# A change to a kernel

A Trainium2 kernel in Tile for eight cores. Each change is traced through the code before it is run; then its result is given, and at the end why.

## The reference

~~~python
import numpy as np
import jax
import jax.numpy as jnp
def _softmax(x, axis=-1):
    return jax.nn.softmax(x, axis=axis)
def _gelu(x):
    return jax.nn.gelu(x, approximate=True)
def _silu(x):
    return jax.nn.silu(x)
def _sigmoid(x):
    return jax.nn.sigmoid(x)
def _layernorm(x, axis=-1, eps=1e-05):
    m = jnp.mean(x, axis=axis, keepdims=True)
    v = jnp.var(x, axis=axis, keepdims=True)
    return (x - m) / jnp.sqrt(v + eps)
def _scatter_add(tgt, idx, src, axis=0):
    return tgt.at[idx].add(src)
def _segment_sum(src, seg, n):
    return jax.ops.segment_sum(src, seg, n)
kernel_name = 'mk_seq_postln_d1_jaxref_r2_00dda2'
def setup_float32(seed: int=0):
    np.random.seed(seed)
    _w = jnp.asarray
    def _L0_attn_setup():
        import jax, jax.numpy as jnp
        import numpy as np
        HEADS = 16
        NUM_LANDMARKS = 64
        PINV_ITERS = 6
        D_MODEL = 512
        def _moore_penrose_pinv(x, num_iters):
            m = x.shape[-1]
            I = jnp.eye(m, dtype=x.dtype)
            V = x
            for _ in range(num_iters):
                KV = x @ V
                V = 0.25 * V @ (13.0 * I - KV @ (15.0 * I - KV @ (7.0 * I - KV)))
            return V
        key = jax.random.key(0)
        k1, k2, k3 = jax.random.split(key, 3)
        b, n, d = (4, 2048, D_MODEL)
        hidden_states = jax.random.normal(k1, (b, n, d), dtype=jnp.float32)
        Wqkv = jax.random.normal(k2, (d, 3 * d), dtype=jnp.float32) * 0.02
        bqkv = jnp.zeros((3 * d,), dtype=jnp.float32)
        Wout = jax.random.normal(k3, (d, d), dtype=jnp.float32) * 0.02
        bout = jnp.zeros((d,), dtype=jnp.float32)
        return {'hidden_states': hidden_states, 'Wqkv': Wqkv, 'bqkv': bqkv, 'Wout': Wout, 'bout': bout}
    _L0_attn_in = _L0_attn_setup()
    def _L0_ffn_setup():
        import jax, jax.numpy as jnp
        import numpy as np
        INT8_MAX = 127.0
        def _absmax_scale(x, axes):
            amax = jnp.max(jnp.abs(x), axis=axes, keepdims=True)
            return jnp.maximum(amax, 1e-12) / INT8_MAX
        key = jax.random.key(0)
        k1, k2 = jax.random.split(key)
        lhs = jax.random.normal(k1, (4, 4096, 512), dtype=jnp.float32)
        rhs = jax.random.normal(k2, (512, 512), dtype=jnp.float32)
        return {'lhs': lhs, 'rhs': rhs}
    _L0_ffn_in = _L0_ffn_setup()
    _d = {'L0_attn_hidden_states': _L0_attn_in['hidden_states'], 'L0_attn_Wqkv': _L0_attn_in['Wqkv'], 'L0_attn_bqkv': _L0_attn_in['bqkv'], 'L0_attn_Wout': _L0_attn_in['Wout'], 'L0_attn_bout': _L0_attn_in['bout'], 'L0_ffn_rhs': _L0_ffn_in['rhs']}
    _x0 = _d['L0_attn_hidden_states']
    _d['L0_attn_hidden_states'] = jax.random.normal(jax.random.fold_in(jax.random.key(0), 1), (8, 2048, 512), dtype=_x0.dtype)
    del _x0
    return _d
def reference_float32(L0_attn_hidden_states, L0_attn_Wqkv, L0_attn_bqkv, L0_attn_Wout, L0_attn_bout, L0_ffn_rhs):
    def _L0_attn_ref(hidden_states, Wqkv, bqkv, Wout, bout):
        import jax, jax.numpy as jnp
        import numpy as np
        HEADS = 16
        NUM_LANDMARKS = 64
        PINV_ITERS = 6
        D_MODEL = 512
        def _moore_penrose_pinv(x, num_iters):
            m = x.shape[-1]
            I = jnp.eye(m, dtype=x.dtype)
            V = x
            for _ in range(num_iters):
                KV = x @ V
                V = 0.25 * V @ (13.0 * I - KV @ (15.0 * I - KV @ (7.0 * I - KV)))
            return V
        b, n, d = hidden_states.shape
        h, m = (HEADS, NUM_LANDMARKS)
        dh = d // h
        scale = 1.0 / np.sqrt(dh).astype(np.float32)
        l = n // m
        qkv = hidden_states @ Wqkv + bqkv
        q, k, v = jnp.split(qkv, 3, axis=-1)
        def to_heads(t):
            return t.reshape(b, n, h, dh).transpose(0, 2, 1, 3)
        q, k, v = (to_heads(q), to_heads(k), to_heads(v))
        q = q * scale
        q_l = q.reshape(b, h, m, l, dh).mean(axis=3)
        k_l = k.reshape(b, h, m, l, dh).mean(axis=3)
        sim1 = jnp.einsum('bhid,bhjd->bhij', q, k_l)
        sim2 = jnp.einsum('bhid,bhjd->bhij', q_l, k_l)
        sim3 = jnp.einsum('bhid,bhjd->bhij', q_l, k)
        attn1 = jax.nn.softmax(sim1, axis=-1)
        attn2 = jax.nn.softmax(sim2, axis=-1)
        attn3 = jax.nn.softmax(sim3, axis=-1)
        attn2_inv = _moore_penrose_pinv(attn2, PINV_ITERS)
        out = attn1 @ (attn2_inv @ (attn3 @ v))
        out = out.transpose(0, 2, 1, 3).reshape(b, n, d)
        out = out @ Wout + bout
        return out
    def _L0_ffn_ref(lhs, rhs):
        import jax, jax.numpy as jnp
        import numpy as np
        INT8_MAX = 127.0
        def _absmax_scale(x, axes):
            amax = jnp.max(jnp.abs(x), axis=axes, keepdims=True)
            return jnp.maximum(amax, 1e-12) / INT8_MAX
        lhs_scale = _absmax_scale(lhs, (2,))
        rhs_scale = _absmax_scale(rhs, (0,))
        q_lhs = jnp.clip(jnp.round(lhs / lhs_scale), -INT8_MAX, INT8_MAX).astype(jnp.int8)
        q_rhs = jnp.clip(jnp.round(rhs / rhs_scale), -INT8_MAX, INT8_MAX).astype(jnp.int8)
        acc = jax.lax.dot_general(q_lhs, q_rhs, (((2,), (0,)), ((), ())), preferred_element_type=jnp.int32)
        return acc.astype(jnp.float32) * lhs_scale * rhs_scale
    x = L0_attn_hidden_states
    x = _layernorm(x + _L0_attn_ref(x, L0_attn_Wqkv, L0_attn_bqkv, L0_attn_Wout, L0_attn_bout), axis=-1)
    x = _layernorm(x + _L0_ffn_ref(x, L0_ffn_rhs), axis=-1)
    return x
_drawn_inputs = setup_float32
def setup_float32(seed=0):
    import zlib
    import numpy as np
    out = dict(_drawn_inputs(seed))
    spreads = {'L0_attn_bqkv': (0.0, 0.1), 'L0_attn_bout': (0.0, 0.278)}
    factors = {'L0_attn_Wqkv': 6.864}
    for name, (base, spread) in spreads.items():
        noise = np.random.default_rng([zlib.crc32(name.encode()), seed]).standard_normal(out[name].shape)
        drawn = base * np.exp(spread * noise) if base else spread * noise
        out[name] = jnp.asarray(drawn.astype(out[name].dtype))
    for name, factor in factors.items():
        out[name] = (out[name] * factor).astype(out[name].dtype)
    return out
def setup_inputs():
    return {k: jnp.asarray(v).astype(jnp.bfloat16) for k, v in setup_float32(0).items()}
def reference(**inputs):
    out = reference_float32(**{k: v.astype(jnp.float32) for k, v in inputs.items()})
    return jax.tree.map(lambda v: v.astype(jnp.bfloat16), out)
~~~

## The kernel

This version passes the check below.

~~~python
import numpy as np
import concourse.bass as bass
import concourse.tile as tile
from concourse import mybir
from concourse.libnrt import (
    PhysicalAddress,
    get_dma_mask_from_physical,
    logical_to_physical_core_id,
)
F32 = mybir.dt.float32
BF = mybir.dt.bfloat16
I32 = mybir.dt.int32
F16 = mybir.dt.float16
ALU = mybir.AluOpType
ACTF = mybir.ActivationFunctionType
AX = mybir.AxisListType
D = 512
NT = 16
NG = 4
H = 16
EPS = 1e-5
SCALE = float(1.0 / np.sqrt(np.float32(32.0)))
MAGIC = 12582912.0
CHUNKS = [2] * 4 + [1] * 8
NS = 16
R_MIN, R_MAX = 1e-30, 1e25
C_MIN, C_MAX = 1e-3, 3e4
FLOOR = 1e-12 * float(np.sqrt(EPS))
PERIOD = 4.427
SLOT = {
    "S0": 65.930,
    "S1": 67.589,
    "E0": 67.499,
    "E1": 69.505,
    "A0": 70.286,
    "A1": 71.407,
    "N0": 71.897,
    "N1": 72.597,
    "TA": 74.833,
    "OT": 75.637,
    "Y": 78.397,
    "B1": 79.971,
    "XN": 81.011,
    "AM": 82.320,
    "SR": 83.500,
    "Q": 85.009,
    "T6": 87.952,
    "TQ": 82.974,
    "QE": 83.920,
    "U": 86.361,
    "B2": 87.718,
    "L2": 89.104,
    "X2": 89.241,
    "SB": 89.260,
    "F": 90.311,
}
SECOND = ("TQ", "QE", "U", "B2", "L2", "X2", "SB", "F")
BACK = [2.885, 2.481, 2.981, 2.873, 2.516, 3.435, 3.638, 3.749, 4.041, 4.32, 4.071, 4.868, 5.413, 4.895, 5.546, 4.936]
FRONT = [-0.47, 0.329, -0.149, 0.515, 0.475, 0.136, 0.695, 0.454, 0.93, 1.022, 1.51, 1.571, 2.096, 2.355, 2.539, 2.407]
ORDER = [
    (t, n)
    for _, t, n in sorted(
        (t * PERIOD + c + (BACK[t] if n in SECOND else FRONT[t]), t, n) for t in range(NT) for n, c in SLOT.items()
    )
]
def input_shard_spec():
    return {"L0_attn_hidden_states": (("core_a", "core_b", "hbm"), None, None)}
def _consts():
    c = np.zeros((128, 128 + 64 + 4), np.float32)
    c[:, :128] = np.eye(128)
    c[:64, 128:192] = np.eye(64)
    c[64:, 128:192] = np.eye(64)
    for j in range(4):
        c[32 * j : 32 * j + 32, 192 + j] = 1.0 / 32
    return c
def kernel(tc, ins, outs):
    nc = tc.nc
    out = outs[0]
    table = nc.inline_tensor(_consts(), name="ctab")
    mine = nc.dram_tensor("mine", [2048, D], BF)
    landing_safe = nc.dram_tensor("landing_safe", [8, 2048, D], BF)
    with tc.sbuf_pool(name="per", bufs=1) as per:
        P = {}
        def keep(name, shape, dt):
            if name not in P:
                P[name] = per.tile(shape, dt, name=name)
            return P[name]
        nc.scalar.preload_act_table_set("natural_log_exp_and_others")
        nidh = per.tile([128, 128], F16, name="nidh")
        ones_b = per.tile([128, 1], BF, name="ones_b")
        m1536 = per.tile([128, 1], F32, name="m1536")
        nc.gpsimd.memset(ones_b[:], 1.0)
        nc.gpsimd.memset(m1536[:], -1536.0)
        ctab = per.tile([128, 196], F32, name="ctab_sb")
        nc.sync.dma_start(ctab[:], table[:])
        st_i = ctab[:, 128:192]
        idb = per.tile([128, 128], BF, name="idb")
        idh = per.tile([128, 128], F16, name="idh")
        pool_m = per.tile([128, 4], BF, name="pool_m")
        nc.vector.tensor_copy(idb[:], ctab[:, 0:128])
        nc.vector.tensor_copy(pool_m[:], ctab[:, 192:196])
        nc.vector.tensor_copy(idh[:], ctab[:, 0:128])
        nc.vector.tensor_scalar(nidh[:], ctab[:, 0:128], -1.0, None, op0=ALU.mult)
        flags = per.tile([1, 8, 1], I32, name="flags")
        unsafe = per.tile([1, 1], I32, name="unsafe")
        cx = Layer(tc, ins, out, keep, idb, idh, pool_m, st_i, nidh, m1536)
        cx.phase_a(safe=False)
        with (
            tc.sbuf_pool(name="land", bufs=1, reuse_waits="tile") as lp,
            tc.sbuf_pool(name="wb", bufs=3, reuse_waits="tile") as wk,
            tc.psum_pool(name="psB", bufs=1, reuse_waits="tile") as ps,
        ):
            land = [lp.tile([128, 7, n, D], BF, name="land%d" % i) for i, n in enumerate(CHUNKS)]
            nsem = len(CHUNKS)
            with tc.collective(replica_groups=[list(range(8))], shared_outs=[l_[:] for l_ in land] + [flags[:]], sems=nsem + 1) as cc:
                def store(ci, t0, n, ot):
                    dst = lambda r: out[r, 128 * t0 : 128 * (t0 + n), :].rearrange("(j p) d -> p j d", p=128)
                    for arm in tc.SwitchCoreId([mybir.EngineType.Pool, mybir.EngineType.SP], n=512):
                        r = arm.logical % 8
                        if r == 0:
                            nc.sync.dma_start(dst(0), ot[:])
                            cc.wait_entry_barrier(synchronizes=[land[ci][:]])
                            tot = 0
                            for s in range(1, 8):
                                ps_ = logical_to_physical_core_id(arm.logical + s, arm.node_id_4, trn_type="TRN2")
                                tot += bin(get_dma_mask_from_physical(ps_, arm.pa.phys)).count("1")
                            cc.wait_inc(cc.sems[ci], tot, acquire=[land[ci][:]])
                            for j in range(n):
                                nc.sync.dma_start(
                                    out[1:8, 128 * (t0 + j) : 128 * (t0 + j + 1), :].rearrange("s p d -> p s d"), land[ci][:, :, j, :]
                                )
                        else:
                            dphys = logical_to_physical_core_id(arm.logical - r, arm.node_id_4, trn_type="TRN2")
                            pa = PhysicalAddress.from_phys(dphys, node_id=arm.node_id_4)
                            cc.remote_dma(
                                land[ci][:, r - 1], ot[:], remote_sem=cc.sems[ci], pid=pa.pnc, routing_id=pa.rid,
                                dma_engine_mask=get_dma_mask_from_physical(arm.pa.phys, dphys),
                            )
                def check(psum_tile):
                    rall = P["rall"]
                    amx = P["amx"]
                    ext = wk.tile([128, 8], F32, name="ext", bufs=1)
                    bad = wk.tile([128, 1], BF, name="bad", bufs=1)
                    flag = wk.tile([1, 1], I32, name="flag", bufs=1)
                    for k, (src, lo, hi) in enumerate(((rall, R_MIN, R_MAX), (amx, C_MIN, C_MAX))):
                        e = ext[:, 4 * k : 4 * k + 4]
                        nc.vector.tensor_reduce(e[:, 0:1], src[:], axis=AX.X, op=ALU.min)
                        nc.vector.tensor_reduce(e[:, 1:2], src[:], axis=AX.X, op=ALU.max)
                        nc.vector.tensor_scalar(e[:, 2:3], e[:, 0:1], lo, None, op0=ALU.is_lt)
                        nc.vector.tensor_scalar(e[:, 3:4], e[:, 1:2], hi, None, op0=ALU.is_gt)
                        nc.vector.tensor_tensor(e[:, 0:1], e[:, 2:3], e[:, 3:4], op=ALU.add)
                    nc.vector.tensor_tensor(bad[:], ext[:, 0:1], ext[:, 4:5], op=ALU.add)
                    pf = psum_tile()
                    nc.tensor.matmul(pf, lhsT=bad[:], rhs=ones_b[:], start=True, stop=True, skip_group_check=True)
                    nc.vector.tensor_copy(flag[:], pf)
                    cc.remote_dma_broadcast_einops(flags[:], flag[:], remote_sem=cc.sems[nsem], repeat="R p f -> S p R f")
                def verdict():
                    cc.wait_inc(cc.sems[nsem], 16, acquire=[flags[:]])
                    nc.vector.tensor_reduce(unsafe[:], flags[:].rearrange("p r f -> p (r f)"), axis=AX.X, op=ALU.max)
                cx.phase_b(wk, ps, False, CHUNKS, store, check)
                verdict()
        again = nc.values_load(unsafe[0:1, 0:1], skip_runtime_bounds_check_because="compared with zero only")
        with tc.If(again > 0):
            cx.phase_a(safe=True)
            with tc.sbuf_pool(name="wc", bufs=3) as wk, tc.psum_pool(name="psC", bufs=1) as ps:
                def hold(ci, t0, n, ot):
                    nc.sync.dma_start(mine[128 * t0 : 128 * (t0 + n), :].rearrange("(j p) d -> p j d", p=128), ot[:])
                cx.phase_b(wk, ps, True, CHUNKS, hold, None)
            with tc.collective(replica_groups=[list(range(8))], shared_outs=[landing_safe[:]], sems=1) as cs:
                cs.remote_dma_broadcast_einops(landing_safe[:], mine[:], remote_sem=cs.sems[0], repeat="R t d -> S R t d")
                cs.wait_inc(cs.sems[0], 16, acquire=[landing_safe[:]])
            nc.sync.dma_start(out[:, :, :], landing_safe[:])
class Layer:
    def __init__(self, tc, ins, out, keep, idb, idh, pool_m, st_i, nidh, m1536):
        self.tc, self.nc, self.ins, self.out, self.keep = tc, tc.nc, ins, out, keep
        self.idb, self.idh, self.pool_m, self.st_i, self.nidh, self.m1536 = idb, idh, pool_m, st_i, nidh, m1536
    def phase_a(self, safe):
        tc = self.tc
        tag = "s" if safe else "f"
        with (
            tc.sbuf_pool(name="pa" + tag, bufs=1) as pa,
            tc.sbuf_pool(name="wa" + tag, bufs=3) as wk,
            tc.psum_pool(name="psA" + tag, bufs=1) as psA,
        ):
            self._phase_a(safe, pa, wk, psA)
    def _phase_a(self, safe, pa, wk, psA):
        nc, keep, idb, idh, pool_m, st_i = self.nc, self.keep, self.idb, self.idh, self.pool_m, self.st_i
        ins = self.ins
        x_in = ins["L0_attn_hidden_states"]
        wqkv, bqkv = ins["L0_attn_Wqkv"], ins["L0_attn_bqkv"]
        wout, bout, rhs_in = ins["L0_attn_Wout"], ins["L0_attn_bout"], ins["L0_ffn_rhs"]
        def pP(shape, dt=F32):
            return psA.tile(shape, dt, name="pp", tag="pp", bufs=2)
        def pV(shape, dt=F32):
            return psA.tile(shape, dt, name="pv", tag="pv", bufs=2)
        x_nat = keep("x_nat", [128, NT, D], BF)
        xv = x_in[0].rearrange("(t p) d -> p t d", p=128)
        w_sb = pa.tile([128, 4, 3 * D], BF, name="w_sb")
        wv_ = wqkv[:].rearrange("(c p) n -> p c n", p=128)
        for i in range(8):
            nc.sync.dma_start(x_nat[:, 2 * i : 2 * i + 2, :], xv[:, 2 * i : 2 * i + 2, :])
        nc.sync.dma_start(w_sb[:, :, D : 2 * D], wv_[:, :, D : 2 * D])
        nc.sync.dma_start(w_sb[:, :, 0:D], wv_[:, :, 0:D])
        nc.sync.dma_start(w_sb[:, :, 2 * D :], wv_[:, :, 2 * D :])
        bias_bf = pa.tile([128, 12], BF, name="bias_bf")
        bv_bf = pa.tile([128, D], BF, name="bv_bf")
        bo_bf = pa.tile([128, D], BF, name="bo_bf")
        with nc.allow_non_contiguous_dma(reason="small bias load"):
            nc.gpsimd.dma_start(bias_bf[:], bqkv[:].rearrange("(c p) -> p c", p=128))
        nc.gpsimd.dma_start(bv_bf[:], bqkv[2 * D : 3 * D].partition_broadcast(128))
        nc.gpsimd.dma_start(bo_bf[:], bout[:].partition_broadcast(128))
        wo_sb = keep("wo_sb", [128, 4, D], BF)
        r_sb = pa.tile([128, 4, D], BF, name="r_sb")
        nc.sync.dma_start(r_sb[:], rhs_in[:].rearrange("(c p) n -> p c n", p=128))
        nc.sync.dma_start(wo_sb[:], wout[:].rearrange("(c p) n -> p c n", p=128))
        biasf = pa.tile([128, 12], F32, name="biasf")
        nc.vector.tensor_copy(biasf[:], bias_bf[:])
        QL = pa.tile([128, 4, 256], F16, name="QL")
        KL = keep("KL", [128, 4, 256], F16)
        nc.gpsimd.memset(QL[:], 0.0)
        nc.gpsimd.memset(KL[:], 0.0)
        BX = pa.tile([128, 8, 128], F16, name="BX")
        BVT = pa.tile([128, 8, 128], F16, name="BVT")
        BAT = pa.tile([128, 8, 128], F16, name="BAT")
        BT5 = pa.tile([128, 8, 128], F16, name="BT5")
        for b_ in (BX, BVT, BAT, BT5):
            nc.gpsimd.memset(b_[:], 0.0)
        M2 = keep("M2", [128, 8, 66], BF)
        nc.gpsimd.memset(M2[:], 0.0)
        nc.gpsimd.memset(M2[0:64, :, 64:65], 1.0)
        nc.gpsimd.memset(M2[64:128, :, 65:66], 1.0)
        v_ext = pa.tile([128, NT, 8, 65], BF, name="v_ext")
        nc.gpsimd.memset(v_ext[:, :, :, 64:65], 1.0)
        rall = keep("rall", [128, NT * NS + 8], F32)
        keep("amx", [128, NT], F32)
        xT = pa.tile([128, 4, 2048], BF, name="xT")
        xbT = pa.tile([128, 4, 64], F16, name="xbT")
        pb = pV([128, 4, 64])
        for t2 in range(NT // 2):
            pt = pP([128, 4, 256], BF)
            for j in range(2):
                t = 2 * t2 + j
                for c in range(4):
                    nc.tensor.transpose(pt[:, c, j * 128 : j * 128 + 128], x_nat[:, t, c * 128 : c * 128 + 128], idb[:])
                for c in range(4):
                    nc.tensor.matmul(
                        pb[:, c, 4 * t : 4 * t + 4], lhsT=x_nat[:, t, c * 128 : c * 128 + 128], rhs=pool_m[:],
                        start=True, stop=True, skip_group_check=True,
                    )
            if t2 % 2 == 0:
                nc.vector.tensor_copy(xT[:, :, t2 * 256 : t2 * 256 + 256], pt[:])
            else:
                nc.scalar.copy(xT[:, :, t2 * 256 : t2 * 256 + 256], pt[:])
        nc.vector.tensor_copy(xbT[:], pb[:])
        klT = pa.tile([128, 4, 64], F16, name="klT")
        for which, BDt in ((0, QL), (1, KL)):
            pl = pV([128, 4, 64])
            for dc in range(4):
                for c in range(4):
                    nc.tensor.matmul(
                        pl[:, dc, :], lhsT=w_sb[:, c, which * D + dc * 128 : which * D + dc * 128 + 128],
                        rhs=xbT[:, c, :], start=(c == 0), stop=(c == 3), skip_group_check=True,
                    )
            tmp = klT if which == 1 else wk.tile([128, 4, 64], F16, name="ltmp", bufs=1)
            nc.vector.tensor_tensor(
                tmp[:], pl[:], biasf[:, 4 * which : 4 * which + 4].unsqueeze(2).to_broadcast([128, 4, 64]), op=ALU.add
            )
            for r in range(4):
                nc.vector.tensor_copy(BDt[32 * r : 32 * r + 32, :, 64 * r : 64 * r + 64], tmp[32 * r : 32 * r + 32, :, :])
        SX = pa.tile([128, 8, 64], F16, name="SX")
        SVT = pa.tile([128, 8, 64], F16, name="SVT")
        p2 = pV([128, 8, 64])
        for pr in range(8):
            dc, hh = pr // 2, pr % 2
            nc.tensor.matmul(p2[:, pr, :], lhsT=QL[:, dc, hh * 128 : hh * 128 + 128], rhs=klT[:, dc, :],
                             start=True, stop=True, skip_group_check=True)
        mx2 = pa.tile([128, 8], F32, name="mx2")
        e2 = pa.tile([128, 8, 64], F32, name="e2")
        s2 = pa.tile([128, 8], F32, name="s2")
        nc.vector.tensor_reduce(mx2[:], p2[:], axis=AX.X, op=ALU.max)
        nc.vector.tensor_tensor(e2[:], p2[:], mx2[:].unsqueeze(2).to_broadcast([128, 8, 64]), op=ALU.subtract)
        nc.scalar.activation(e2[:], e2[:], ACTF.Exp, scale=SCALE)
        nc.vector.tensor_reduce(s2[:], e2[:], axis=AX.X, op=ALU.add)
        nc.vector.reciprocal(s2[:], s2[:])
        nc.vector.tensor_tensor(SX[:], e2[:], s2[:].unsqueeze(2).to_broadcast([128, 8, 64]), op=ALU.mult)
        halves = [(z, slice(64 * z, 64 * z + 64)) for z in (0, 1)]
        for z, sl in halves:
            nc.vector.tensor_copy(BX[sl, :, 64 * z : 64 * z + 64], SX[sl])
        pX = pV([128, 8, 128], F16)
        for pr in range(8):
            nc.tensor.transpose(pX[:, pr, :], BX[:, pr, :], idh[:])
        nc.vector.tensor_copy(BVT[:], pX[:])
        for z, sl in halves:
            nc.vector.tensor_copy(SVT[sl], pX[sl, :, 64 * z : 64 * z + 64])
        def bdmm(lhs, rhs):
            p = pV([128, 8, 64])
            for pr in range(8):
                nc.tensor.matmul(p[:, pr, :], lhsT=lhs[:, pr, :], rhs=rhs[:, pr, :], start=True, stop=True, skip_group_check=True)
            return p
        def ident_times(val, name):
            tl = pa.tile([128, 64], F16, name=name)
            nc.vector.tensor_scalar(tl[:], st_i, val, None, op0=ALU.mult)
            return tl
        i7, i15, i13 = ident_times(7.0, "i7"), ident_times(15.0, "i15"), ident_times(13.0, "i13")
        bc8 = lambda a: a.unsqueeze(1).to_broadcast([a.shape[0], 8, 64])
        S3 = pa.tile([128, 8, 64], F16, name="S3")
        S7 = pa.tile([128, 8, 64], F16, name="S7")
        for it in range(6):
            pAT = bdmm(BX, SVT)
            pA = bdmm(BVT, SX)
            nc.vector.tensor_tensor(S7[:], bc8(i7[:]), pA[:], op=ALU.subtract)
            for z, sl in halves:
                nc.scalar.copy(BAT[sl, :, 64 * z : 64 * z + 64], pAT[sl])
            pT2 = bdmm(BAT, S7)
            nc.vector.tensor_tensor(S3[:], bc8(i15[:]), pT2[:], op=ALU.subtract)
            pT4 = bdmm(BAT, S3)
            for z, sl in halves:
                nc.vector.tensor_tensor(BT5[sl, :, 64 * z : 64 * z + 64], bc8(i13[sl]), pT4[sl], op=ALU.subtract)
            pW = bdmm(BT5, SVT)
            if it < 5:
                nc.scalar.mul(SVT[:], pW[:], 0.25)
            for z, sl in halves:
                nc.vector.tensor_scalar(BVT[sl, :, 64 * z : 64 * z + 64], pW[sl], 0.25, None, op0=ALU.mult)
        kT = pa.tile([128, 4, 2048], BF, name="kT")
        qT = keep("qT", [128, 4, 2048], BF)
        wdq = keep("wdq", [128, 4, D], BF)
        rT = pa.tile([128, 4, D], BF, name="rT")
        ram = pa.tile([128, 4], F32, name="ram")
        rsc = pa.tile([128, 4], F32, name="rsc")
        rinv = pa.tile([128, 4], F32, name="rinv")
        def quant_in():
            for nn in range(4):
                pt = pP([128, 4, 128], BF)
                for c in range(4):
                    nc.tensor.transpose(pt[:, c, :], r_sb[:, c, nn * 128 : nn * 128 + 128], idb[:])
                nc.vector.tensor_copy(rT[:, nn, :], pt[:].rearrange("p a b -> p (a b)"))
                nc.vector.tensor_reduce(ram[:, nn : nn + 1], rT[:, nn, :], axis=AX.X, op=ALU.max, apply_absolute_value=True)
            nc.vector.tensor_scalar(rsc[:], ram[:], 1e-12, 1.0 / 127.0, op0=ALU.max, op1=ALU.mult)
            nc.vector.reciprocal(rinv[:], rsc[:])
            nc.vector.tensor_scalar(rsc[:], rsc[:], -1.0, None, op0=ALU.mult)
            for nn in range(4):
                rq = wk.tile([128, D], F32, name="rq", bufs=2)
                nc.vector.tensor_scalar(rq[:], rT[:, nn, :], rinv[:, nn : nn + 1], MAGIC, op0=ALU.mult, op1=ALU.add)
                nc.vector.tensor_scalar(rT[:, nn, :], rq[:], MAGIC, rsc[:, nn : nn + 1], op0=ALU.subtract, op1=ALU.mult)
        def quant_out():
            for c in range(4):
                pt = pP([128, 4, 128], BF)
                for nn in range(4):
                    nc.tensor.transpose(pt[:, nn, :], rT[:, nn, c * 128 : c * 128 + 128], idb[:])
                nc.vector.tensor_copy(wdq[:, c, :], pt[:].rearrange("p a b -> p (a b)"))
        def proj_T(dst, base, g):
            for dc in range(4):
                p = pP([128, 512])
                for c in range(4):
                    nc.tensor.matmul(p[:], lhsT=w_sb[:, c, base + dc * 128 : base + dc * 128 + 128],
                                     rhs=xT[:, c, g * 512 : g * 512 + 512], start=(c == 0), stop=(c == 3))
                bcol = biasf[:, base // 128 + dc : base // 128 + dc + 1]
                nc.scalar.activation(dst[:, dc, g * 512 : g * 512 + 512], p[:], ACTF.Identity, bias=bcol, scale=1.0)
        def proj_v(t):
            p = pP([128, 512])
            for c in range(4):
                nc.tensor.matmul(p[:], lhsT=xT[:, c, t * 128 : t * 128 + 128], rhs=w_sb[:, c, 2 * D : 3 * D],
                                 start=(c == 0), stop=(c == 3))
            nc.vector.tensor_copy(v_ext[:, t, :, 0:64], p[:].rearrange("p (a b) -> p a b", a=8))
        pU = [psA.tile([128, 4, 65], F32, name="pu%d" % i) for i in range(2)]
        def accumulate(pr, lhsT, t):
            nc.tensor.matmul(pU[pr // 4][:, pr % 4, :], lhsT=lhsT, rhs=v_ext[:, t, pr, :],
                             start=(t == 0 and pr % 4 == 0), stop=(t == NT - 1), skip_group_check=True)
        def attn3(t):
            e3 = wk.tile([128, 8, 128], BF, name="e3")
            for hf in range(2):
                ps = psA.tile([128, 4, 128], F32, name="ss", tag="ss", bufs=2)
                for k in range(2):
                    nc.tensor.matmul(ps[:, 2 * k : 2 * k + 2, :], lhsT=kT[:, 2 * hf + k, t * 128 : t * 128 + 128],
                                     rhs=QL[:, 2 * hf + k, :], start=True, stop=True, skip_group_check=True)
                nc.scalar.activation(e3[:, 4 * hf : 4 * hf + 4, :], ps[:], ACTF.Exp, scale=SCALE)
            for pr in range(8):
                accumulate(pr, e3[:, pr, :], t)
        def attn3_shifted(pr):
            dc, hh = pr // 2, pr % 2
            m3 = wk.tile([128, 4], F32, name="m3")
            m3s = wk.tile([128, 1], F32, name="m3s")
            sims = wk.tile([128, 4, 512], F32, name="sims", bufs=1)
            for g in range(NG):
                ps = psA.tile([128, 512], F32, name="ss", tag="ss", bufs=2)
                nc.tensor.matmul(ps[:], lhsT=QL[:, dc, hh * 128 : hh * 128 + 128], rhs=kT[:, dc, g * 512 : g * 512 + 512],
                                 start=True, stop=True)
                nc.vector.tensor_reduce(m3[:, g : g + 1], ps[:], axis=AX.X, op=ALU.max)
                nc.vector.tensor_copy(sims[:, g, :], ps[:])
            nc.vector.tensor_reduce(m3s[:], m3[:], axis=AX.X, op=ALU.max)
            nc.vector.tensor_scalar(m3s[:], m3s[:], -SCALE, None, op0=ALU.mult)
            e3n = wk.tile([128, 2048], BF, name="e3n", bufs=1)
            nc.scalar.activation(e3n[:], sims[:].rearrange("p a b -> p (a b)"), ACTF.Exp, bias=m3s[:], scale=SCALE)
            for t in range(NT):
                ptr = pP([128, 128], BF)
                nc.tensor.transpose(ptr[:], e3n[:, 128 * t : 128 * t + 128], idb[:])
                e3T = wk.tile([128, 128], BF, name="e3T")
                nc.vector.tensor_copy(e3T[:], ptr[:])
                accumulate(pr, e3T[:], t)
        for g in range(NG):
            proj_T(kT, D, g)
            for t in range(4 * g, 4 * g + 4):
                proj_v(t)
            if g == 1:
                quant_in()
            if g == 2:
                quant_out()
            if not safe:
                for t in range(4 * g, 4 * g + 4):
                    attn3(t)
            proj_T(qT, 0, g)
            nc.gpsimd.tensor_tensor(x_nat[:, 4 * g : 4 * g + 4, :], x_nat[:, 4 * g : 4 * g + 4, :],
                                    bo_bf[:].unsqueeze(1).to_broadcast([128, 4, D]), op=ALU.add)
        if safe:
            for pr in range(8):
                attn3_shifted(pr)
        rU = rall[:, NT * NS :]
        U = pa.tile([128, 8, 64], F16, name="U")
        for hb in range(2):
            nc.vector.reciprocal(rU[:, 4 * hb : 4 * hb + 4], pU[hb][:, :, 64])
            nc.vector.tensor_tensor(U[:, 4 * hb : 4 * hb + 4, :], pU[hb][:, :, 0:64],
                                    rU[:, 4 * hb : 4 * hb + 4].unsqueeze(2).to_broadcast([128, 4, 64]), op=ALU.mult)
        nc.vector.tensor_tensor(U[:], U[:], bv_bf[:].rearrange("p (a b) -> p a b", a=8), op=ALU.add)
        pM = bdmm(BVT, U)
        for z, sl in halves:
            nc.vector.tensor_copy(M2[sl, :, 32 * z : 32 * z + 32], pM[sl, :, 32 * z : 32 * z + 32])
    def phase_b(self, wk, psB, safe, chunks, store, check):
        nc, keep, idb, idh = self.nc, self.keep, self.idb, self.idh
        m1536 = self.m1536
        x_b, qT, wo_sb, wdq = keep("x_nat", None, None), keep("qT", None, None), keep("wo_sb", None, None), keep("wdq", None, None)
        KL, M2, rall, amx = keep("KL", None, None), keep("M2", None, None), keep("rall", None, None), keep("amx", None, None)
        nidh = self.nidh
        def pB(tag, shape, bufs, dt=F32):
            return psB.tile(shape, dt, name=tag, tag=tag, bufs=bufs)
        e1s, ons, onTs, xns, q16s, t16s, ams, us, mv2s, qTts, ots = ({} for _ in range(11))
        place = {}
        t0 = 0
        for ci, n in enumerate(chunks):
            for j in range(n):
                place[t0 + j] = (ci, t0, n, j)
            t0 += n
        trb = pB("tr", [128, 2, 512], 1, F16)
        P = {}
        def tr_half(h, dt):
            v = trb[:, h, :]
            return (v if dt == F16 else v.bitcast(dt)).rearrange("p (a b) -> p a b", a=4)
        def scores(t, hf):
            if t not in e1s:
                e1s[t] = wk.tile([128, 8, 128], BF, name="e1", bufs=4)
            tok = slice(128 * t, 128 * t + 128)
            if safe:
                ps = pB("sim", [128, 8, 64], 2)
                for k in range(2):
                    nc.tensor.matmul(ps[:, 4 * k : 4 * k + 4, :], lhsT=qT[:, 2 * hf + k, tok], rhs=KL[:, 2 * hf + k, :],
                                     start=True, stop=True, skip_group_check=True)
                m1 = wk.tile([128, 8], F32, name="m1")
                d1 = wk.tile([128, 8, 64], F32, name="d1", bufs=2)
                e1n = wk.tile([128, 8, 64], BF, name="e1n", bufs=2)
                nc.vector.tensor_reduce(m1[:], ps[:], axis=AX.X, op=ALU.max)
                nc.vector.tensor_tensor(d1[:], ps[:], m1[:].unsqueeze(2).to_broadcast([128, 8, 64]), op=ALU.subtract)
                nc.scalar.activation(e1n[:], d1[:], ACTF.Exp, scale=SCALE)
                pt = tr_half(0, BF)
                for k in range(4):
                    nc.tensor.transpose(pt[:, k, :], e1n[:, 2 * k : 2 * k + 2, :].rearrange("p a b -> p (a b)"), idb[:])
                nc.vector.tensor_copy(e1s[t][:, 4 * hf : 4 * hf + 4, :], pt)
                return
            ps = pB("sim", [128, 4, 128], 2)
            for k in range(4):
                pr = 4 * hf + k
                nc.tensor.matmul(ps[:, k, :], lhsT=KL[:, pr // 2, 128 * (pr % 2) : 128 * (pr % 2) + 128],
                                 rhs=qT[:, pr // 2, tok], start=True, stop=True, skip_group_check=True)
            P[t, "sim", hf] = ps
        def exps(t, hf):
            if not safe:
                nc.scalar.activation(e1s[t][:, 4 * hf : 4 * hf + 4, :], P[t, "sim", hf][:], ACTF.Exp, scale=SCALE)
        def attn(t, hf):
            if t not in ons:
                ons[t] = wk.tile([128, 8, 2, 32], BF, name="on")
            po = P[t, "po", hf] = pB("po", [128, 4, 66], 2)
            for k in range(4):
                nc.tensor.matmul(po[:, k, :], lhsT=e1s[t][:, 4 * hf + k, :], rhs=M2[:, 4 * hf + k, :],
                                 start=True, stop=True, skip_group_check=True)
        def norm(t, hf):
            po = P[t, "po", hf]
            r = rall[:, NS * t + 8 * hf : NS * t + 8 * hf + 8].rearrange("p (q h) -> p q h", q=4)
            nc.vector.reciprocal(r, po[:, :, 64:66])
            nc.vector.tensor_tensor(ons[t][:, 4 * hf : 4 * hf + 4], po[:, :, 0:64].rearrange("p q (h e) -> p q h e", h=2),
                                    r.unsqueeze(3).to_broadcast([128, 4, 2, 32]), op=ALU.mult)
        def attn_T(t):
            pt = P[t, "tr"] = tr_half(0, BF)
            flat = ons[t][:].rearrange("p q h e -> p (q h e)")
            for c in range(4):
                nc.tensor.transpose(pt[:, c, :], flat[:, c * 128 : c * 128 + 128], idb[:])
        def attn_T_out(t):
            onTs[t] = wk.tile([128, 4, 128], BF, name="onT")
            nc.scalar.copy(onTs[t][:], P[t, "tr"])
        def stats(p, t, name):
            mv = P[t, name] = wk.tile([128, 2], F32, name=name, bufs=4)
            st = wk.tile([128, 6], F32, name="st")
            nc.vector.bn_stats(st[:], p[:])
            nc.vector.bn_aggr(mv[:], st[:])
        def out_proj(t):
            py = P[t, "y"] = pB("yu", [128, D], 3)
            nc.tensor.matmul(py[:], lhsT=idb[:], rhs=x_b[:, t, :], start=True, stop=False)
            for k in range(4):
                nc.tensor.matmul(py[:], lhsT=onTs[t][:, k, :], rhs=wo_sb[:, k, :], start=False, stop=(k == 3))
        def centre(t):
            xns[t] = wk.tile([128, D], F32 if safe else F16, name="xn", bufs=4)
            nc.scalar.activation(xns[t][:], P[t, "y"][:], ACTF.Identity, bias=P[t, "mv"][:, 0:1], scale=-1.0)
        def absmax(t):
            nc.vector.tensor_reduce(amx[:, t : t + 1], xns[t][:], axis=AX.X, op=ALU.max, apply_absolute_value=True)
        def scales(t):
            am = ams[t] = wk.tile([128, 4], F32, name="am", bufs=6)
            nc.vector.tensor_scalar(am[:, 0:1], amx[:, t : t + 1], FLOOR, 1.0 / 127.0, op0=ALU.max, op1=ALU.mult)
            nc.vector.reciprocal(am[:, 2:3], am[:, 0:1])
        def quantise(t):
            q16s[t] = wk.tile([128, D], F16, name="q16", bufs=4)
            nc.vector.tensor_scalar(q16s[t][:], xns[t][:], ams[t][:, 2:3], 1536.0, op0=ALU.mult, op1=ALU.add)
        def residual(t):
            am = ams[t]
            t16s[t] = wk.tile([128, D], F16, name="t16", bufs=4)
            nc.gpsimd.tensor_scalar(t16s[t][:], xns[t][:], am[:, 2:3], 1.0, op0=ALU.mult, op1=ALU.mult)
            nc.gpsimd.tensor_scalar(am[:, 1:2], P[t, "mv"][:, 1:2], EPS, EPS, op0=ALU.add, op1=ALU.mult)
            nc.gpsimd.tensor_tensor(am[:, 3:4], am[:, 2:3], am[:, 2:3], op=ALU.mult)
            nc.gpsimd.tensor_tensor(am[:, 3:4], am[:, 3:4], am[:, 1:2], op=ALU.mult)
        def quant_T(t):
            pt = P[t, "tq"] = tr_half(1, F16)
            for c in range(4):
                nc.tensor.transpose(pt[:, c, :], q16s[t][:, c * 128 : c * 128 + 128], idh[:])
        def quant_T_out(t):
            qTts[t] = wk.tile([128, 4, 128], BF, name="qTt")
            if t % 2:
                nc.vector.tensor_scalar(qTts[t][:], P[t, "tq"], -1536.0, None, op0=ALU.add)
            else:
                nc.scalar.activation(qTts[t][:], P[t, "tq"], ACTF.Identity, bias=m1536[:], scale=1.0)
        def ffn(t):
            pu = P[t, "u"] = pB("yu", [128, D], 3)
            for k in range(4):
                nc.tensor.matmul(pu[:], lhsT=qTts[t][:, k, :], rhs=wdq[:, k, :], start=(k == 0), stop=False)
            nc.tensor.matmul(pu[:], lhsT=nidh[:], rhs=t16s[t][:], start=False, stop=True)
        def ln2_log(t):
            r2 = P[t, "r2"] = wk.tile([128, 4], F32, name="r2")
            nc.scalar.activation(r2[:, 2:3], P[t, "mv2"][:, 1:2], ACTF.Ln, bias=ams[t][:, 3:4], scale=1.0)
        def ln2_exp(t):
            nc.scalar.activation(P[t, "r2"][:, 3:4], P[t, "r2"][:, 2:3], ACTF.Exp, scale=-0.5)
        def ln2_bias(t):
            r2 = P[t, "r2"]
            nc.vector.scalar_tensor_tensor(r2[:, 1:2], P[t, "mv2"][:, 0:1], -1.0, r2[:, 3:4], op0=ALU.mult, op1=ALU.mult)
        def finish(t):
            r2 = P[t, "r2"]
            ci, first, n, j = place[t]
            if j == 0:
                ots[ci] = wk.tile([128, n, D], BF, name="ot%d" % n, bufs=4)
            nc.scalar.activation(ots[ci][:, j, :], P[t, "u"][:], ACTF.Identity, bias=r2[:, 1:2], scale=r2[:, 3:4])
            if j == n - 1:
                store(ci, first, n, ots[ci])
        step = {
            "S0": lambda t: scores(t, 0), "S1": lambda t: scores(t, 1), "E0": lambda t: exps(t, 0), "E1": lambda t: exps(t, 1),
            "A0": lambda t: attn(t, 0), "A1": lambda t: attn(t, 1), "N0": lambda t: norm(t, 0), "N1": lambda t: norm(t, 1),
            "TA": attn_T, "OT": attn_T_out, "Y": out_proj, "B1": lambda t: stats(P[t, "y"], t, "mv"),
            "XN": centre, "AM": absmax, "SR": scales, "Q": quantise, "T6": residual,
            "TQ": quant_T, "QE": quant_T_out, "U": ffn, "B2": lambda t: stats(P[t, "u"], t, "mv2"),
            "L2": ln2_log, "X2": ln2_exp, "SB": ln2_bias, "F": finish,
        }
        ET = mybir.EngineType
        with self.tc.manual_schedule(engines={ET.PE, ET.Activation, ET.DVE}):
            for t, name in ORDER:
                step[name](t)
                if (t, name) == (NT - 1, "U") and check is not None:
                    check(lambda: pB("po", [128, 4, 66], 2)[0:1, 0, 0:1])
~~~

## The check

Each version is built for the chip and then run in the instruction-level simulator with its race detector on. The run must end, and the outputs must be finite and agree with the reference within bounds. A version can fail by a data race, a semaphore race, a deadlock, NaN or inf, wrong values, a read of memory that it has not written, or a refusal by the build. The simulator fills memory that was never written with NaN and refuses most reads of bytes that still belong to an earlier tile. Tile gives a tile its slot at its first write; tiles of one tag take their slots in the order in which the code first writes them, while other ready work may be reordered; a deadlock over slots is found when the kernel is built.

## Change 1, to the kernel above

~~~diff
--- before.py
+++ after.py
@@ -23,7 +23,7 @@
 MAGIC = 12582912.0
 CHUNKS = [2] * 4 + [1] * 8
 NS = 16
-R_MIN, R_MAX = 1e-30, 1e25
+R_MIN, R_MAX = 1e-1, 1e25
 C_MIN, C_MAX = 1e-3, 3e4
 FLOOR = 1e-12 * float(np.sqrt(EPS))
 PERIOD = 4.427
@@ -459,10 +459,10 @@
                 nc.vector.tensor_reduce(m1[:], ps[:], axis=AX.X, op=ALU.max)
                 nc.vector.tensor_tensor(d1[:], ps[:], m1[:].unsqueeze(2).to_broadcast([128, 8, 64]), op=ALU.subtract)
                 nc.scalar.activation(e1n[:], d1[:], ACTF.Exp, scale=SCALE)
-                pt = tr_half(0, BF)
+                pt = pB("sim", [128, 4, 128], 2, BF)
                 for k in range(4):
                     nc.tensor.transpose(pt[:, k, :], e1n[:, 2 * k : 2 * k + 2, :].rearrange("p a b -> p (a b)"), idb[:])
-                nc.vector.tensor_copy(e1s[t][:, 4 * hf : 4 * hf + 4, :], pt)
+                nc.vector.tensor_copy(e1s[t][:, 4 * hf : 4 * hf + 4, :], pt[:])
                 return
             ps = pB("sim", [128, 4, 128], 2)
             for k in range(4):
~~~

### Trace

1. Hunk 1 raises `R_MIN` from 1e-30 to 1e-1. It is used only in `check`, as `lo` for `rall`. Hunk 2, in the `safe` branch of `scores`, replaces `pt = tr_half(0, BF)` (half of the one-bank `trb`) by a new tile of tag "sim", bufs 2, shape [128,4,128] BF. The copy now reads `pt[:]`.

2. Does the new bound change the path taken? `rall` holds `reciprocal(po[:, :, 64:66])`, the inverse of a sum of 64 unshifted exponentials, and in its last 8 columns the inverse of a sum of 2048. A sum of 64 terms near 1 gives about 0.016, and 2048 terms give about 0.0005. The minimum is therefore below 0.1 on practically every partition, so `is_lt` gives 1, `bad` is at least 1 and the matmul with `ones_b` gives about 128. After the broadcast and the `max`, `again > 0` holds on all eight cores. The fallback now runs and decides the output, so it needs tracing as live code.

3. `phase_a(safe=True)`: is `x_nat` given the bias twice? The eight loads rewrite `x_nat` before the `gpsimd.tensor_tensor` adds `bo_bf`, so it is added once. `KL` and `M2` are cleared by memset and filled again. `P` returns the same kept tiles.

4. `attn3_shifted` accumulation: `pr` is outer here. For pr=0, t=0 `start` is True and clears the bank's bits. For pr=1, t=0 there is no `start`, and its columns 65..129 still have clear bits, so it overwrites; t=1..15 add. pr=4 opens `pu1`, another bank. The Trainium skill's PSUM page states this idiom for groups on disjoint columns. The shift `m3s` is minus SCALE times the row maximum, matching rows of `sims`; the transposed e3T is [token, landmark pair], the same lhsT layout as `e3[:, pr, :]`.

5. `scores` safe, values: `ps[:, 4k:4k+4, :]` takes 256 columns of `KL[:, 2hf+k]`, four heads of 64, so ps is 8 heads by 64, 2048 bytes. Transposing `e1n[:, 2k:2k+2]` gives 128 landmark rows of pair 4hf+k by 128 tokens, which is what `attn` reads. Input, identity and output are BF; pt is 1024 bytes with even, aligned runs. The DVE copy takes PSUM to SBUF, which is legal.

6. PSUM space: tr 1, sim 2, po 2, yu 3 make 8 banks. pt is smaller than ps, so tag "sim" stays at one bank per slot.

7. Do ps and pt block each other on two slots? Trip one: ps slot 0, pt slot 1. Trip two (hf=1): ps needs slot 0, whose last reader is the DVE subtract of trip one; pt needs slot 1, whose last reader is the DVE copy of trip one. Both precede in code order on the manually ordered DVE. Trips 17 and 32 repeat this. Within a trip the chain PE ps, DVE reduce and subtract, ACT exp, PE transposes, DVE copy runs forward only. No tile is held across calls, since the safe path never stores `P[t,"sim",hf]` and `exps` returns at once. No cycle.

8. Bank conflict: could PE write pt while DVE reads ps? They lie in different slots, thus different banks. A later ps in slot 0 waits on the release of the earlier one.

9. With S0 gone from `trb`, does half 0 lose a writer? `attn_T` writes all four blocks of half 0 before `attn_T_out`, and `quant_T` fills half 1. Nothing reads the removed bytes.

10. The rest of phase B: `xn` becomes F32; `absmax`, `quantise` and the GpSimd `residual` read SBUF only. `q16` rounds on the F16 write near 1536, as before. SBUF sizes are unchanged by the diff.

11. Output: `hold` stores twelve chunks covering 16 tiles into `mine`; the broadcast reads `mine` and fills `landing_safe`, a buffer no earlier code touches. `wait_inc(cs.sems[0], 16, acquire=...)` follows the same count as the flags broadcast, and then `out` is rewritten. On core 0 the earlier `out` stores inside the switch arms precede this by Tile's tracking of the tensor. The ordering inside the collective helpers is not printed.

12. Weighing: no fault has a line behind it. The riskiest new access is the transpose into the second "sim" slot, closed by the in-order DVE copy that releases it. The remaining risk is the newly live fallback and its final collective. The forecast is a pass with the shifted softmax result.

Verdict before the run: it passes the check (chance of passing: 80 in 100).

### Result

The version passed the check.

## Why change 1 passed

A near version gave wrong values:

~~~text
AssertionError: relative error 1.088694e+00 > 2e-2
assert 1.088693664867148 < 0.02
~~~

From that version to this one:

~~~diff
--- before.py
+++ after.py
@@ -460,8 +460,8 @@
                 nc.vector.tensor_tensor(d1[:], ps[:], m1[:].unsqueeze(2).to_broadcast([128, 8, 64]), op=ALU.subtract)
                 nc.scalar.activation(e1n[:], d1[:], ACTF.Exp, scale=SCALE)
-                pt = tr_half(0, BF)
+                pt = pB("sim", [128, 4, 128], 2, BF)
                 for k in range(4):
                     nc.tensor.transpose(pt[:, k, :], e1n[:, 2 * k : 2 * k + 2, :].rearrange("p a b -> p (a b)"), idb[:])
-                nc.vector.tensor_copy(e1s[t][:, 4 * hf : 4 * hf + 4, :], pt)
+                nc.vector.tensor_copy(e1s[t][:, 4 * hf : 4 * hf + 4, :], pt[:])
                 return
             ps = pB("sim", [128, 4, 128], 2)
~~~

The place that could most easily break is the safe branch of `scores`. The raised `R_MIN` sends every core there; that is likely from the size of the exponential sums, and the near version's error shows that the fallback decides the output.

There `pt = tr_half(0, BF)` would write the half of `trb` that `attn_T` fills and `attn_T_out` reads. `trb` is one long-lived tile, so no slot rotation separates the uses. PE, Activation and DVE follow `ORDER`. From the code, TA of tile 0 stands at 74.833 - 0.47 = 74.363, S0 of tile 2 at 8.854 + 65.930 - 0.149 = 74.635, and OT of tile 0 at 75.637 - 0.47 = 75.167.

S0 of tile 2 would therefore overwrite the transposed attention before OT copies it. The same holds for tiles 0 to 13 except tile 3. Every access is ordered, so the detector has nothing to report; the values are finite and wrong, which fits the relative error of 1.088694.

`pt = pB("sim", [128, 4, 128], 2, BF)` gives the transpose its own tile, released by the copy that follows. The rule comes from the code: program order on a shared tile orders the accesses but does not preserve a value still needed.

The starting kernel has the same `tr_half(0, BF)` line; `R_MIN = 1e-30` kept that branch from deciding its output. A chip run of this version: not run.

The trace in hindsight. The forecast was right. Step 7 decided it: the new "sim" tile's lifetime closes within one call, with its copy before the slot is needed again. Step 2 rightly made the fallback live. Step 9 looked at half 0 of `trb` but only asked whether it loses a writer; it never placed S0 of tile t+2 between TA and OT of tile t, so what the new line prevents went unseen. Step 11 rested on collective helpers that are not printed; the pass settles that doubt for the simulator only. Steps 3 and 4, on the safe `phase_a`, are also borne out by the pass in the simulator.

To carry over. When a change makes a dormant branch live under a fixed interleaved order, place its writes to any long-lived shared scratch tile between the other users' write and read, using the order's real numbers; ordered accesses can still destroy a needed value without any race report.
